# A change to a kernel

A Trainium2 kernel in raw Bass. Each change is traced through the code before it is run; then its result is given, and at the end why.

## The kernel

This version passes the check below. Parts that the changes do not touch are left out, as marked.

~~~python
from collections import namedtuple
from contextlib import ExitStack
import numpy as np
import concourse.bass as bass
import concourse.mybir as mybir
F32 = mybir.dt.float32
F32R = mybir.dt.float32r
I32 = mybir.dt.int32
ALU = mybir.AluOpType
ACT = mybir.ActivationFunctionType
P = 128
BANK = 512
BANKS = 8
HI, LO = 0, 1
# ... lines 15 to 25 left out
def build(nc, x, adj_t, w1, w2, w3, wg0, bg0, wg1, bg1, wih_t, whh_t, bih, bhh, out):
    B, N, F = x.shape
    H1, H2 = w1.shape[1], w2.shape[1]
    MT = N // P
    HALVES = N // BANK
    K2, K3 = H1 // P, H2 // P
    PAIRS = B // 2
    G4 = SKIPS * P
    assert F == P and HALVES == 2 and w3.shape[1] == F and wih_t.shape == (SKIPS, F, 4 * F)
    ctx = ExitStack()
    with ctx:
# ... lines 37 to 42 left out
        def sb(name, shape, dt, at=None):
            size = 4 * int(np.prod(shape[1:]))
            return nc.alloc_sbuf_tensor_at(name, shape, dt, offset=place(size) if at is None else at)
        KB = 1024
        adj_at = place(2 * MT * N * 4)
        adj = sb("adj", [P, 2, MT, N], F32R, adj_at)
        square = sb("square", [P, MT, N], F32, adj_at + MT * N * 4)
        xb_at = place(4 * B * N)
        xb = sb("xb", [P, B, MT, F], F32, xb_at)
        node = sb("node", [P, 2, N], F32R)
        big_at = place(32 * KB)
        y1 = sb("y1", [P, 2, N], F32R, big_at)
        h1 = sb("h1", [P, 2, MT, H1], F32R, big_at + 8 * KB)
        h2 = sb("h2", [P, 2, K3, N], F32R, big_at)
        adj_raw = sb("adj_raw", [P, MT, N], F32, big_at)
        lw = sb("lw", [P, 2, 2 * SKIPS - 1, G4], F32R, big_at)
        rowsum = sb("rowsum", [P, N], F32R, big_at + 28 * KB)
# ... lines 60 to 65 stand in the diff
        hs_at = r2_at + 8 * KB
        h0 = sb("h0", [P, 2, N], F32R, hs_at)
        r3_at = place(16 * KB)
        s3 = sb("s3", [P, 2, MT, 2, F], F32R, r3_at)
        w0_at = place(4 * 2 * (H1 + K2 * H2 + K3 * F))
        w1s = sb("w1s", [P, 2, H1], F32R, w0_at)
        w2s = sb("w2s", [P, 2, K2, H2], F32R, w0_at + 8 * H1)
        w3s = sb("w3s", [P, K3, 2, F], F32R, w0_at + 8 * (H1 + K2 * H2))
        lw_raw_at = place(4 * (2 * SKIPS - 1) * G4 + 64)
        lw_raw = sb("lw_raw", [P, 2 * SKIPS - 1, G4], F32, lw_raw_at)
        WIDE, NARROW = BANK + 2, 4 * RUN
        lstm_end = [r3_at]
        def lstm(name, shape, dt):
            at = lstm_end[0]
            lstm_end[0] += (4 * int(np.prod(shape[1:])) + 63) // 64 * 64
            return sb(name, shape, dt, at)
        ht = lstm("ht", [P, 2, N], F32R)
# ... lines 83 to 86 left out
        hstep = lstm("hstep", [P, 2, BANK], F32R)
        hstep_x = lstm("hstep_x", [P, 2, NARROW], F32R)
        assert lstm_end[0] <= lw_raw_at + 4 * (2 * SKIPS - 1) * G4 + 64
        lstm_end[0] = adj_at
        ht_last = lstm("ht_last", [P, 2, N], F32R)
# ... lines 92 to 95 left out
        hstep_last = lstm("hstep_last", [P, 2, BANK], F32R)
        assert lstm_end[0] <= adj_at + 2 * MT * N * 4
        hw_late = sb("hw_late", [P, 2, RUNS * PITCH], F32R, xb_at)
        OUT_BEFORE_LATE = 4
        assert 4 * 2 * RUNS * PITCH <= 3 * 4 * N
        wg_raw_at = place(2 * KB)
        wg_raw = sb("wg_raw", [P, 4, F], F32, wg_raw_at)
        wgs = sb("wgs", [P, 2, 2, F], F32R)
        cross_at = place(2 * KB)
        bparts = sb("bparts", [P, 2, 2, F], F32R, cross_at)
        bias0 = [sb("bias0_a", [P, BANK], F32, cross_at), sb("bias0_b", [P, BANK], F32, wg_raw_at)]
        brow = sb("brow", [P, 2, F], F32R)
        ident_f = sb("ident_f", [P, P], F32)
        ones = sb("ones", [P, P], F32R)
        lb_raw = sb("lb_raw", [P, 2, SKIPS * 4], F32)
        lb = sb("lb", [P, SKIPS * 4], F32)
        sel = sb("sel", [P, 4], F32)
        stats = sb("stats", [P, 16, 6], F32)
        mv = sb("mv", [P, 16, 2], F32)
        took_wait = sb("took_wait", [P, 2], F32)
        newton = sb("newton", [P, 3, 16], F32)
        assert top[0] <= nc.sbuf_usable_end
# ... lines 118 to 124 stand in the diff
        w0_in = sem("w0_in")
        lw_in = sem("lw_in")
        eye_set = sem("eye_set")
        const_set = sem("const_set")
        own = sem("own")
        ln_step = sem("ln_step")
        cell_step = sem("cell_step")
        sq_done = sem("sq_done")
        sq_act = sem("sq_act")
        adj_used = sem("adj_used")
        a_mm, a_hi, a_lo = sem("a_mm"), sem("a_hi"), sem("a_lo")
        a_ln = sem("a_ln")
        b_mm, b_hi, b_lo = sem("b_mm"), sem("b_hi"), sem("b_lo")
        acc_step = sem("acc_step")
        acc_hi, acc_lo = sem("acc_hi"), sem("acc_lo")
        sum_mm, sum_hi, sum_lo = sem("sum_mm"), sem("sum_hi"), sem("sum_lo")
        bias_mm, bias_set = sem("bias_mm"), sem("bias_set")
        bias_add = sem("bias_add")
        lw_hi, lw_lo = sem("lw_hi"), sem("lw_lo")
        gate_mm = sem("gate_mm")
        gate_act = sem("gate_act")
        cell_done = sem("cell_done")
        tanh_done = sem("tanh_done")
        h_done = sem("h_done")
        runs_set = sem("runs_set")
        fin_mm = sem("fin_mm")
        fin_add = sem("fin_add")
        shift_set = sem("shift_set")
        out_ready = sem("out_ready")
        half_ready = sem("half_ready")
        out_done = sem("out_done")
        A1, P1, A2, P2, P3, A3 = HALVES, MT * H1 // BANK, HALVES * K2, HALVES * K3, 2 * HALVES, MT // 2
        A_MM = A1 + P1 + A2 + P2 + P3
        A_LO = A_MM + 1
# ... lines 159 to 166 stand in the diff
        assert K3 == 4 and len(TAIL_UNITS) == P2 + P3
        def tail_unit(j, *unit):
            return j * A_MM + A1 + P1 + A2 + TAIL_UNITS.index(unit)
        assert A_MM_PAIR % BANKS == 0
        def a_lo_of(q):
            if q < 0:
                return a_lo_of(q + A_MM_PAIR) - A_LO_PAIR
            if q >= 2 * A_MM:
# ... lines 175 to 180 stand in the diff
        B_MM = 8
        GB = 6
        def splits(slot):
            return slot < B - 1
        def b_lo_of(slot, r):
            return r + 1 + (r >= 6 and splits(slot))
        Step = namedtuple("Step", "stream p s w0 n back held")
        WINDOWS = {1: BANK, 2: N // 2, 3: 4 * RUN, 4: 3 * RUN}
        X, Y, Z = 0, 1, 2
        def step(stream, p, s, w0=0, back=None, held=False):
            return Step(stream, p, s, w0, WINDOWS[p], (2 if stream == X else 1) if back is None else back, held)
        def finished_by(item, begun):
# ... lines 193 to 196 left out
        SLOT = [step(Y, 1, 0), ("stats", 3), ("adj_x", 0, 0, 8), ("ahead",), step(X, 3, 0),
                ("adj_x", 1, 0, 8), step(X, 3, 1), ("wg0", 0), ("wg0", 1), ("ahead",), step(X, 3, 2),
                ("adj_h", 0, 0, 4), ("adj_h", 0, 4, 8), ("ahead",), step(X, 4, 0), ("ahead",),
                step(Y, 1, 0, BANK), ("ahead",), step(X, 4, 1), ("ahead",), ("adj_h", 1, 0, 6),
# ... lines 201 to 203 left out
        DRAIN = [("adj_x", 0, 0, 4), step(Y, 1, 0, held=True), step(X, 3, 0), ("adj_x", 0, 4, 8),
                ("ahead",), ("adj_x", 1, 0, 4), step(Y, 1, 0, BANK), ("adj_x", 1, 4, 8),
# ... lines 206 to 209 left out
        LAST = [step(Z, 1, 0), step(Y, 3, 1, back=2, held=True), step(Z, 1, 0, BANK),
# ... lines 211 to 305 left out
        def span(u):
            return slice(0, u.n)
        def h_in(slot, back):
            return ht_last if slot - back == B - 1 else ht
        def runs_in(slot, back):
            return hw_last if slot - back == B - 1 else hw_late if slot - back == B - 2 else hw
        def full_in(slot, back):
            return hfull_last if slot - back == B - 1 else hfull_late if slot - back == B - 2 else hfull
# ... lines 314 to 327 left out
        def spread(of, first, rows):
            return bass.AP(tensor=of, offset=first, ap=[[int(np.prod(of.shape[1:])), P], *rows,
                                                        [1, PER_BLOCK], [PER_BLOCK, RUN]])
        def half_of_runs(part, odd):
            return part.rearrange("q (a b s v) -> q s b a v", a=PER_BLOCK, s=2, v=PITCH)[:, odd, :, :, 0:RUN]
        def loop_slot_steps_match():
            for slot in (LOOP0, LOOP0 + 1):
                for k in range(len(steps_of(slot))):
                    assert needs(slot, k) == needs(slot + 2, k)
        loop_slot_steps_match()
        def whh(p):
            return SKIPS + p - 2
        def f32(ap):
            return ap.bitcast(F32)
# ... lines 342 to 358 stand in the diff
            sp.dma_start(lb_raw[:, 0, :], bih).then_inc(lw_in, 16)
            sp.dma_start(lb_raw[:, 1, :], bhh).then_inc(lw_in, 16)
            sp.dma_start(lw_raw[:, 0:SKIPS, :], wih_t.rearrange("s f g -> f s g")).then_inc(lw_in, 16)
            sp.dma_start(lw_raw[:, SKIPS:, :], whh_t[1:].rearrange("s f g -> f s g")).then_inc(lw_in, 16)
            sp.wait_ge(a_mm, PAIRS * A_MM_PAIR - A3)
            for m in range(MT):
                sp.dma_start(adj_raw[:, m, :], adj_t[m * P:(m + 1) * P, :]).then_inc(adj_in[m], 16)
            with sp.Fori(0, B - 1) as b:
                sp.wait_ge(out_ready, b + 1)
                sp.dma_start(out[bass.ds(b, 1)].rearrange("b (t p) c -> p (b t) c", p=P),
                             xb[:, bass.ds(b, 1)].rearrange("p b t c -> p (b t) c")
                             ).then_inc(out_done, 16)
            for v, done in ((0, (out_ready, B)), (1, (half_ready, 1))):
                sp.wait_ge(*done)
                sp.dma_start(out[B - 1].rearrange("(t p) c -> p t c", p=P)[:, 4 * v:4 * v + 4, :],
                             xb[:, B - 1, 4 * v:4 * v + 4, :]).then_inc(out_done, 16)
            sp.wait_ge(out_done, 16 * (B + 1))
        @block.gpsimd
        def _(pool):
            nc.gpsimd.memset(ident_f[:], 1.0).then_inc(eye_set, 1)
            pool.wait_ge(eye_set, 1)
            nc.gpsimd.affine_select(out=ident_f[:], in_=ident_f[:], compare_op=ALU.is_equal, fill=0.0,
                                    base=0, pattern=[[-1, P]], channel_multiplier=1).then_inc(eye_set, 1)
            back = 1
            for slot in range(back, SLOTS):
                steps = steps_of(slot)
                ready = max(k for k, u in enumerate(steps) if u.p == 1 and u.back == back)
                if slot - back < B - 2:
                    ready = max([ready] + [k for k, u in enumerate(steps) if (u.p, u.s) == (4, 2)])
                if slot - back == B - 2:
                    pool.wait_ge(out_done, 16 * OUT_BEFORE_LATE)
                pool.wait_ge(h_done, AHEAD["unit"][slot] + ready + 1)
                of, to = h_in(slot, back), runs_in(slot, back)
                for i in (HI, LO):
                    last = nc.gpsimd.tensor_copy(half_of_runs(to[:, i, :], 0), f32(spread(of, i * N, [[N // 2, 2]])))
                last.then_inc(runs_set, 1)
        @block.tensor
        def _(pe):
            def product(dst, stat, mov, start, stop):
                pe.matmul(dst, stat(HI), mov(HI), start=start, stop=False)
                pe.matmul(dst, stat(HI), mov(LO), start=False, stop=False)
                return pe.matmul(dst, stat(LO), mov(HI), start=False, stop=stop)
            def adj_by(dst, src, half, m0=0, m1=MT, tile_ready=None):
                for m in range(m0, m1):
                    if tile_ready is not None:
                        tile_ready(m)
                    last = product(dst, lambda i: src(i, m),
                                   lambda i: adj[:, i, m, half * BANK:(half + 1) * BANK], m == 0, m == MT - 1)
# ... lines 407 to 441 stand in the diff
                            bank_free(q)
                            def x_tile(i, m):
                                return node[:, i, m * P:(m + 1) * P]
                            m0 = 0
                            if (j, half) == (1, 0):
                                m0 = MT // 2
                                adj_by(ps[:, q % BANKS, :], x_tile, half, 0, m0)
                                turn_half(0, 1)
                            adj_by(ps[:, q % BANKS, :], x_tile, half, m0).then_inc(a_mm, 1)
# ... lines 451 to 463 stand in the diff
                    for half in range(HALVES):
# ... lines 465 to 471 stand in the diff
                    y2_unit = h1_unit + P1
                    for what, half, g in TAIL_UNITS:
# ... lines 474 to 480 stand in the diff
                            last.then_inc(a_mm, 1)
# ... lines 482 to 488 stand in the diff
                        elif half == 0:
                            turn_half(j, half)
                        q += 1
# ... lines 492 to 498 stand in the diff
                        for t in range(2):
                            nt = (2 * u + t) * P
                            dst = ps[:, (q + u) % BANKS, 2 * t * F:(2 * t + 2) * F]
                            for a, b in ((HI, HI), (HI, LO), (LO, HI)):
                                last = pe.matmul(dst, adj[:, a, m, nt:nt + P],
                                                 s3[:, b, m, :, :].rearrange("p j c -> p (j c)"),
                                                 start=(m == 0 and t == 0 and (a, b) == (HI, HI)),
                                                 stop=(m == MT - 1 and a == LO), skip_group_check=True)
                        if m == MT - 1:
                            last.then_inc(a_mm, 1)
# ... lines 509 to 514 stand in the diff
            def bias_product(dst, stat, mov, start):
                return pe.matmul(dst, stat, mov, start=start, stop=True)
            def pe_slot(slot, turn):
                waited = [-1]
                def lo_reached(n):
                    if n > waited[0]:
                        waited[0] = n
                        pe.wait_ge(b_lo, ahead("lo", slot, turn, B_PRE + n))
                def bank_free(r):
                    if r >= 2:
                        lo_reached(b_lo_of(slot, r - 2))
                    elif slot == 0 and r == 1:
                        pe.wait_ge(a_lo, A_PRE + PAIRS * A_LO_PAIR)
                    elif slot >= 3:
                        pe.wait_ge(fin_add, ahead("fin", slot, turn, r - 1))
                def mm_unit(r):
                    return ps[:, GB + r % 2, :]
                if slot == 0:
                    pe.wait_ge(a_lo, A_PRE + PAIRS * A_LO_PAIR - 1)
                if 0 < slot < B:
                    lo_reached(0)
                k, gate, n_fin, begun = 0, 0, 0, False
                for item in items(slot):
                    if isinstance(item, Step) or item[0] == "ahead":
# ... lines 539 to 541 left out
                        if u.p == 1:
                            lo_reached(0)
                        names = gates_of(u.s)
                        reads = needs(slot, k)
                        def gate_bank(a):
                            return ps[:, (AHEAD["gate"][slot] + gate + a) % GB, 0:u.n]
# ... lines 548 to 574 left out
                    elif item[0] == "adj_x":
                        _, half, m0, m1 = item
# ... lines 577 to 584 left out
                    elif item[0] == "wg0":
# ... lines 586 to 588 left out
                        for t in range(4):
                            nt = (4 * v + t) * P
                            dst = mm_unit(2 + v)[:, t * F:(t + 1) * F]
# ... lines 592 to 594 left out
                    elif item[0] == "rowsum":
                        pe.wait_ge(acc_lo, 1)
                        pe.wait_ge(const_set, 1)
                        for half in range(HALVES):
                            cols = slice(half * BANK, (half + 1) * BANK)
# ... lines 600 to 611 left out
                    elif item[0] == "adj_h":
                        _, half, m0, m1 = item
                        if m0 == 0:
                            bank_free(4 + half)
                        def h_tile_ready(m):
                            lo_reached(b_lo_of(slot, 2 + m // 4))
                        last = adj_by(mm_unit(4 + half), lambda i, m: node[:, i, m * P:(m + 1) * P], half,
# ... lines 619 to 621 left out
                    elif item[0] == "wg1":
                        half = item[1]
                        bank_free(6 + half)
                        lo_reached(b_lo_of(slot, 4 + half))
                        cols = slice(half * BANK, (half + 1) * BANK)
                        product(mm_unit(half), lambda i: wgs[:, i, 1, :], lambda i: z[:, i, cols],
                                True, False)
                        bias_product(mm_unit(half), brow[:, 1, :], rowsum[:, cols], False).then_inc(b_mm, 1)
                    elif item[0] == "fin":
                        _, v, back = item
# ... lines 632 to 635 left out
                        if slot < B:
                            lo_reached(b_lo_of(slot, 6 + v))
                        else:
                            lo_reached(0)
                            pe.wait_ge(fin_add, ahead("fin", slot, turn, n_fin - 1))
                        for t in range(4):
                            at = (2 * v + t // 2) * OPEN_BLOCK + t % 2 * P
                            last = pe.transpose(mm_unit(v)[:, t * F:(t + 1) * F], full_in(slot, back)[:, at:at + P],
                                                ident_f[:])
                        last.then_inc(fin_mm, 1)
                        n_fin += 1
            slots(pe, pe_slot)
        @block.scalar
        def _(act):
            def x_hi(batch, done):
# ... lines 651 to 685 stand in the diff
                    for half in range(HALVES):
# ... lines 687 to 694 stand in the diff
                            hi_part(h2[:, HI, g, cols], ACT.Relu)
                        elif what == TURNED:
                            act.wait_ge(a_mm, mm0 + (q + 1))
                            nc.scalar.activation(
# ... lines 699 to 704 stand in the diff
                    act.wait_ge(adj_used, (PAIRS - 1) * (MT - 1) + (m + 1))
                else:
                    act.wait_ge(a_mm, PAIRS * A_MM_PAIR)
                nc.scalar.activation(adj[:, HI, m, :], adj_raw[:, m, :], ACT.Copy).then_inc(b_hi, 1)
            act.wait_ge(acc_step, ADDED - 1)
            nc.scalar.activation(h0[:, HI, :], tile_sum[:], ACT.Copy).then_inc(acc_hi, 1)
            def act_slot(slot, turn):
                def hi_part(r, dst, func):
                    act.wait_ge(b_mm, ahead("mm", slot, turn, r + 1))
                    nc.scalar.activation(dst, ps[:, GB + r % 2, :], func).then_inc(b_hi, 1)
                k, gate, begun, n_ended = 0, 0, [], 0
                for item in items(slot):
                    if isinstance(item, Step):
# ... lines 718 to 720 left out
                        if back is not None:
                            act.wait_ge(h_done, ahead("unit", slot, turn, k - back + 1))
                        for g in gates_of(u.s):
                            act.wait_ge(gate_mm, ahead("gate", slot, turn, gate + 1))
                            col = (u.p - 1) * 4 + g
                            nc.scalar.activation(gates_in(u.stream)[:, g, at],
                                                 ps[:, (AHEAD["gate"][slot] + gate) % GB, 0:u.n],
# ... lines 728 to 737 left out
                    if item[0] == "weights":
                        act.wait_ge(lw_in, 16 * 8)
                        act.wait_ge(b_lo, MT)
                        for i in range(LW):
                            nc.scalar.activation(lw[:, HI, i, :], lw_raw[:, i, :], ACT.Copy).then_inc(lw_hi, 1)
                    cols = None if len(item) == 1 else slice(item[1] * BANK, (item[1] + 1) * BANK)
                    if item[0] == "adj_x" and item[3] == MT:
                        hi_part(item[1], z[:, HI, cols], ACT.Copy)
                    elif item[0] == "rowsum":
                        act.wait_ge(sum_mm, 1)
                        nc.scalar.activation(h0[:, HI, :], ps[:, 0:2, :].rearrange("p a c -> p (a c)"),
                                             ACT.Copy).then_inc(sum_hi, 1)
                    elif item[0] == "bias":
                        act.wait_ge(bias_mm, 1)
                        for v in range(2):
                            nc.scalar.activation(bias0[v][:], ps[:, v, :], ACT.Copy).then_inc(bias_set, 1)
                    elif item[0] == "wg0":
                        act.wait_ge(bias_add, ahead("bias", slot, turn, item[1] + 1))
                        nc.scalar.activation(node[:, HI, cols], ps[:, GB + item[1], :], ACT.Relu).then_inc(b_hi, 1)
# ... lines 757 to 769 left out
        def _(dve):
            def lo_part(dst, src, hi, done):
                nc.vector.tensor_tensor(dst, src, f32(hi), ALU.subtract).then_inc(done, 1)
# ... lines 773 to 777 left out
            def x_lo(batch, done):
                src = xb[:, batch:batch + 1] if isinstance(batch, int) else xb[:, bass.ds(batch, 1)]
                lo_part(node[:, LO, :], src.rearrange("p b t c -> p (b t c)"), node[:, HI, :], done)
# ... lines 781 to 785 left out
            def group_stats(groups, at, rows_last=None):
# ... lines 787 to 789 left out
                for g, _ in groups:
# ... lines 791 to 804 left out
                for i in range(NEWTON):
                    dve.wait_ge(ln_step, at + (5 + 3 * i))
                    nc.vector.scalar_tensor_tensor(out=t, in0=y, scalar=-0.5, in1=v, op0=ALU.mult,
                                                   op1=ALU.mult).then_inc(ln_step, 1)
                    dve.wait_ge(ln_step, at + (5 + 3 * i + 1))
                    nc.vector.tensor_tensor(t, t, y, ALU.mult).then_inc(ln_step, 1)
                    dve.wait_ge(ln_step, at + (5 + 3 * i + 2))
                    nc.vector.scalar_tensor_tensor(out=y, in0=t, scalar=1.5, in1=y, op0=ALU.add,
                                                   op1=ALU.mult).then_inc(ln_step, 1)
            def scale_rows(groups, at, done):
                dve.wait_ge(ln_step, at + LN_STEPS)
                for g, rows in groups:
# ... lines 817 to 838 stand in the diff
                    w3s[:, :, HI, :], a_lo)
            def pair(it, first=False):
                if not first:
# ... lines 842 to 861 stand in the diff
                                h1[:, HI, 2 * u:2 * u + 2, :].rearrange("p t g -> p (t g)"), a_lo)
                        q, n_hi = q + 1, n_hi + 1
                    if j == 0 and not first:
                        scale_rows(pair_rows(it - 1), (it - 1) * LN_STEPS, a_ln)
                    for half in range(HALVES):
                        for k in range(K2):
                            hi_ready()
# ... lines 869 to 884 stand in the diff
                            hi_ready()
                            hi = s3[:, HI, 4 * half:4 * half + 4, j, :]
                            lo_part(s3[:, LO, 4 * half:4 * half + 4, j, :], bank().rearrange("p (t c) -> p t c", t=4),
                                    hi, a_lo)
                        q, n_hi = q + 1, n_hi + 1
            def pair_sums(it):
                for u in range(A3):
                    q = 2 * A_MM + u
                    dve.wait_ge(a_mm, it * A_MM_PAIR + (q + 1))
                    rows = xb[:, pick(it * 2, 2), 2 * u:2 * u + 2, :]
                    nc.vector.tensor_tensor(rows, rows, ps[:, q % BANKS, :].rearrange(
                        "p (t j c) -> p j t c", t=2, j=2), ALU.add).then_inc(a_lo, 1)
            def pair_rows(it):
                return [(MT * j + t, xb[:, pick(it * 2 + j, 1), t, :].rearrange("p b c -> p (b c)"))
                        for j in range(2) for t in range(MT)]
            def pair_stats(it):
                dve.wait_ge(a_lo, it * A_LO_PAIR + (A_PRE + A_LO_PAIR))
                group_stats(pair_rows(it), it * LN_STEPS)
            pair(0, first=True)
# ... lines 904 to 912 left out
            nc.vector.tensor_tensor(wgs[:, LO, :, :], wg_raw[:, 0:2, :], f32(wgs[:, HI, :, :]), ALU.subtract)
            nc.vector.tensor_tensor(bparts[:, LO, :, :], wg_raw[:, 2:4, :], f32(bparts[:, HI, :, :]),
# ... lines 915 to 918 left out
            nc.vector.scalar_tensor_tensor(out=brow[:].rearrange("p a c -> p (a c)"),
                                           in0=f32(bparts[:, LO, :, :]).rearrange("p a c -> p (a c)"),
# ... lines 921 to 926 left out
            for m in range(MT):
                for n in range(1 if m == 0 else m + 2, min(m + 3, ADDED)):
                    dve.wait_ge(adj_in[n], 32)
# ... lines 930 to 940 left out
            def dve_slot(slot, turn):
                def hi_ready(n):
                    dve.wait_ge(b_hi, ahead("lo", slot, turn, B_PRE + n))
# ... lines 944 to 948 left out
                for item in items(slot):
                    if isinstance(item, Step):
# ... lines 951 to 966 left out
                        for v in finished_by(u, begun):
# ... lines 968 to 979 left out
                            if v.s < v.p - 1:
                                to = hstep_in(v.stream)[:, :, span(v)]
                                hi, lo = to[:, HI], to[:, LO]
                            elif v.p == 1:
# ... lines 984 to 986 left out
                                hi, lo = to[:, HI], to[:, LO]
                            elif v.p == 2:
                                hi, lo = (half_of_runs(runs_in(slot, v.back)[:, i, :], 1) for i in (HI, LO))
                                h = spread(gates_in(v.stream), GO * WIDE, [[N // BLOCKS, 2]])
                            else:
                                hi, lo = (runs_in(slot, v.back)[:, i, :].rearrange(
                                    "q (w s v) -> q s w v", s=3, v=PITCH)[:, 2, :, 0:RUN] for i in (HI, LO))
                                h = h.rearrange("q (w v) -> q w v", v=RUN)
                            nc.vector.tensor_copy(hi, h).then_inc(cell_step, 1)
# ... lines 996 to 998 left out
                            if (v.p, v.s) == (3, 2):
                                dve.wait_ge(h_done, ahead("unit", slot, turn, n_ended))
                                hi, lo = (f32(runs_in(slot, v.back)[:, i, :]).rearrange(
# ... lines 1002 to 1015 left out
                    cols = None if len(item) == 1 else slice(item[1] * BANK, (item[1] + 1) * BANK)
# ... lines 1017 to 1046 left out
                    elif item[0] == "fin":
                        _, v, back = item
# ... lines 1049 to 1051 left out
                        nc.vector.tensor_tensor(rows, rows, ps[:, GB + v, :], ALU.add).then_inc(fin_add, 1)
# ... lines 1053 to 1106 left out
~~~

## The check

Each version is built for the chip and then run in the instruction-level simulator with its race detector on. The run must end, and the outputs must be finite and agree with the reference within bounds. A version can fail by a data race, a semaphore race, a deadlock, NaN or inf, wrong values, a read of memory that it has not written, or a refusal by the build. The simulator fills memory that was never written with NaN and refuses most reads of bytes that still belong to an earlier tile.

## Change 1, to the kernel above

~~~diff
--- before.py
+++ after.py
@@ -60,6 +60,8 @@
         r2_at = place(16 * KB)
         y2 = sb("y2", [P, 2, K2, N], F32R, r2_at)
         s3t = sb("s3t", [P, N], F32, r2_at)
+        node_b = sb("node_b", [P, 2, N], F32R, r2_at + 8 * KB)
+        assert 4 * (H1 + K2 * H2 + K3 * F) <= 8 * KB
         w0_raw = sb("w0_raw", [P, H1 + K2 * H2 + K3 * F], F32, r2_at)
         tile_sum = sb("tile_sum", [P, N], F32, r2_at + 4 * N)
         z = sb("z", [P, 2, N], F32R, r2_at)
@@ -118,7 +120,8 @@
         ps = ctx.enter_context(nc.psum_tensor("ps", [P, BANKS, BANK], F32))
         def sem(name):
             return ctx.enter_context(nc.semaphore(name))
-        x0_in = sem("x0_in")
+        x0_in, x1_in = sem("x0_in"), sem("x1_in")
+        adj0_left_in = sem("adj0_left_in")
         xr_in = sem("xr_in")
         adj_in = [sem(f"adj_in{m}") for m in range(MT)]
         w1_in = sem("w1_in")
@@ -159,8 +162,12 @@
         A_MM_PAIR, A_LO_PAIR = 2 * A_MM + A3, 2 * A_LO + A3
         A_HI = A_LO - HALVES
         A_HI_PAIR = 2 * A_HI
-        A_PRE = 1 + MT + 2
-        W1_AT = 5
+        PRE = ["adj0 left", "x0 first", "adj0 right", "x0 rest", "adj1", "x1", "adj2", "adj3", "adj4", "w1", "adj5",
+               "adj6", "adj7", "w2 w3"]
+        X_FIRST = 2
+        A_PRE = len(PRE) - 1
+        def prepared(name):
+            return PRE.index(name) + 1
         H2_UNIT, S3_UNIT, TURNED = 0, 1, 2
         TAIL_UNITS = ([(H2_UNIT, 0, g) for g in range(K3)] + [(H2_UNIT, 1, 0), (H2_UNIT, 1, 1), (S3_UNIT, 0, 0), (H2_UNIT, 1, 2), (H2_UNIT, 1, 3),
                       (TURNED, 0, 0), (S3_UNIT, 1, 0), (TURNED, 1, 0)])
@@ -175,6 +182,12 @@
                 return 2 * A_LO + (q - 2 * A_MM) + 1
             j, r = divmod(q, A_MM)
             return j * A_LO + r + 1 + (r >= A1 + P1 + A2)
+        def a_lo_of_first(q):
+            if q < 0:
+                return 0
+            if q >= A_MM + A1:
+                return a_lo_of(q)
+            return q - A_MM + A1 + 2 if q >= A_MM else q + 2 + (A1 if q >= A1 else 0)
         LW = 2 * SKIPS - 1
         B_PRE = MT
         ADDED = 7
@@ -342,17 +355,23 @@
         block = ctx.enter_context(nc.Block())
         @block.sync
         def _(sp):
-            for m in range(MT):
+            x0 = x[0].rearrange("(t p) c -> p t c", p=P)
+            for half, landed in ((0, adj0_left_in), (1, adj_in[0])):
+                cols = slice(half * BANK, (half + 1) * BANK)
+                tiles = slice(0, X_FIRST) if half == 0 else slice(X_FIRST, MT)
+                sp.dma_start(square[:, 0, cols], adj_t[0:P, cols]).then_inc(landed, 16)
+                sp.dma_start(xb[:, 0, tiles], x0[:, tiles]).then_inc(x0_in, 16)
+            for m in range(1, MT):
+                sp.dma_start(square[:, m, :], adj_t[m * P:(m + 1) * P, :]).then_inc(adj_in[m], 16)
                 if m == 1:
-                    sp.dma_start(xb[:, 0], x[0].rearrange("(t p) c -> p t c", p=P)).then_inc(x0_in, 16)
-                if m == W1_AT:
+                    sp.dma_start(xb[:, 1], x[1].rearrange("(t p) c -> p t c", p=P)).then_inc(x1_in, 16)
+                if m == 4:
                     sp.dma_start(w0_raw[:, 0:H1], w1).then_inc(w1_in, 16)
-                sp.dma_start(square[:, m, :], adj_t[m * P:(m + 1) * P, :]).then_inc(adj_in[m], 16)
             sp.dma_start(w0_raw[:, H1:H1 + K2 * H2].rearrange("p (k g) -> p k g", k=K2),
                          w2.rearrange("(k p) g -> p k g", p=P)).then_inc(w0_in, 16)
             sp.dma_start(w0_raw[:, H1 + K2 * H2:].rearrange("p (k g) -> p k g", k=K3),
                          w3.rearrange("(k p) g -> p k g", p=P)).then_inc(w0_in, 16)
-            for b in range(1, B):
+            for b in range(2, B):
                 sp.dma_start(xb[:, b], x[b].rearrange("(t p) c -> p t c", p=P)).then_inc(xr_in, 16)
             for k, small in enumerate((wg0, wg1, bg0, bg1)):
                 sp.dma_start(wg_raw[:, k, :], small).then_inc(lw_in, 16)
@@ -407,35 +426,49 @@
                 return last
             def pair_products(it, first=False):
                 waited = [-A_PRE]
+                lo_of = a_lo_of_first if first else a_lo_of
                 def lo_reached(n):
                     if n > waited[0]:
                         waited[0] = n
                         pe.wait_ge(a_lo, it * A_LO_PAIR + (A_PRE + n))
                 def bank_free(q):
-                    lo_reached(a_lo_of(q - BANKS))
+                    if first and q < A_MM and q % BANKS in (A_MM % BANKS, A_MM % BANKS + 1):
+                        lo_reached(lo_of(A_MM + q % BANKS - A_MM % BANKS))
+                    elif first and A_MM <= q - BANKS < A_MM + A1:
+                        lo_reached(lo_of(q - 2 * BANKS))
+                    else:
+                        lo_reached(lo_of(q - BANKS))
                 def turn_half(j, half):
                     q = tail_unit(j, TURNED, half, 0)
                     bank_free(q)
-                    lo_reached(a_lo_of(tail_unit(j, S3_UNIT, half, 0)))
+                    lo_reached(lo_of(tail_unit(j, S3_UNIT, half, 0)))
                     for t in range(4):
                         nt = (4 * half + t) * P
                         last = pe.transpose(ps[:, q % BANKS, t * F:(t + 1) * F], s3t[:, nt:nt + P], ident_f[:])
                     last.then_inc(a_mm, 1)
                 for j in range(2):
                     q = j * A_MM
-                    if j == 1:
+                    if j == 1 and not first:
                         lo_reached(a_lo_of(A1 + P1 + A2 - 1) + 1)
-                    elif first:
-                        lo_reached(1 - A_PRE)
-                    if first and j == 0:
-                        for m in range(MT):
-                            lo_reached(1 + (m + 1) + (m >= W1_AT) - A_PRE)
+                    if first:
+                        def prepared_by_now(name):
+                            lo_reached(prepared(name) - A_PRE)
+                        def both_halves(of, q0, m):
                             for half in range(HALVES):
-                                last = product(ps[:, half, :], lambda i: node[:, i, m * P:(m + 1) * P],
+                                if m == 0:
+                                    prepared_by_now(("adj0 left", "adj0 right")[half])
+                                last = product(ps[:, (q0 + half) % BANKS, :], lambda i: of[:, i, m * P:(m + 1) * P],
                                                lambda i: adj[:, i, m, half * BANK:(half + 1) * BANK],
                                                m == 0, m == MT - 1)
                                 if m == MT - 1:
                                     last.then_inc(a_mm, 1)
+                        for m in range(MT) if j == 0 else ():
+                            prepared_by_now("x0 first" if m == 0 else f"adj{m}")
+                            both_halves(node, 0, m)
+                            if m > 0:
+                                prepared_by_now("x1")
+                                for n in range(0 if m == 1 else m, m + 1):
+                                    both_halves(node_b, A_MM, n)
                         q += HALVES
                     else:
                         for half in range(HALVES):
@@ -451,13 +484,16 @@
                             q += 1
                     lo_reached(0)
                     per = BANK // H1
+                    y_in = node if first and j == 1 else y1
                     for u in range(P1):
                         bank_free(q)
-                        lo_reached(a_lo_of(j * A_MM + u * per * P // BANK))
+                        lo_reached(lo_of(j * A_MM + u * per * P // BANK))
                         for t in range(per):
                             nt = (u * per + t) * P
+                            if first and (j, u, t) == (1, 0, per - 1):
+                                turn_half(0, 1)
                             last = product(ps[:, q % BANKS, t * H1:(t + 1) * H1],
-                                           lambda i: y1[:, i, nt:nt + P], lambda i: w1s[:, i, :], True, True)
+                                           lambda i: y_in[:, i, nt:nt + P], lambda i: w1s[:, i, :], True, True)
                         last.then_inc(a_mm, 1)
                         q += 1
                     h1_unit = j * A_MM + A1
@@ -465,7 +501,7 @@
                         for k in range(K2):
                             bank_free(q)
                             def h1_ready(m):
-                                lo_reached(a_lo_of(h1_unit + m // per))
+                                lo_reached(lo_of(h1_unit + m // per))
                             adj_by(ps[:, q % BANKS, :], lambda i, m: h1[:, i, m, k * P:(k + 1) * P], half,
                                    tile_ready=h1_ready if half == 0 and k == 0 else None).then_inc(a_mm, 1)
                             q += 1
@@ -474,7 +510,7 @@
                         cols = slice(half * BANK, (half + 1) * BANK)
                         if what == H2_UNIT:
                             bank_free(q)
-                            lo_reached(a_lo_of(y2_unit + (half + 1) * K2 - 1))
+                            lo_reached(lo_of(y2_unit + (half + 1) * K2 - 1))
                             for k in range(K2):
                                 last = product(ps[:, q % BANKS, :], lambda i: w2s[:, i, k, g * P:(g + 1) * P],
                                                lambda i: y2[:, i, k, cols], k == 0, k == K2 - 1)
@@ -482,7 +518,7 @@
                         elif what == S3_UNIT:
                             bank_free(q)
                             for k in range(K3):
-                                lo_reached(a_lo_of(tail_unit(j, H2_UNIT, half, k)))
+                                lo_reached(lo_of(tail_unit(j, H2_UNIT, half, k)))
                                 last = product(ps[:, q % BANKS, :], lambda i: w3s[:, k, i, :],
                                                lambda i: h2[:, i, k, cols], k == 0, k == K3 - 1)
                             last.then_inc(a_mm, 1)
@@ -492,7 +528,7 @@
                 for m in range(MT):
                     if m == 1:
                         turn_half(1, 1)
-                    lo_reached(a_lo_of(tail_unit(1, TURNED, m // 4, 0)))
+                    lo_reached(lo_of(tail_unit(1, TURNED, m // 4, 0)))
                     for u in range(A3):
                         if m == 0:
                             bank_free(q + u)
@@ -509,6 +545,8 @@
                     if m < MT - 1:
                         last.then_inc(adj_used, 1)
             pe.wait_ge(eye_set, 2)
+            for _ in range(24):
+                pe.transpose(ps[:, BANKS - 3, 0:P], ident_f[:], ident_f[:])
             pair_products(0, first=True)
             with pe.Fori(1, PAIRS) as it:
                 pair_products(it)
@@ -651,35 +689,55 @@
                 src = xb[:, batch:batch + 1] if isinstance(batch, int) else xb[:, bass.ds(batch, 1)]
                 nc.scalar.activation(node[:, HI, :], src.rearrange("p b t c -> p (b t c)"),
                                      ACT.Copy).then_inc(done, 1)
+            def adj_hi(m, cols, squared):
+                if squared is None:
+                    nc.scalar.activation(square[:, m, cols], square[:, m, cols], ACT.Square).then_inc(sq_act, 1)
+                    act.wait_ge(sq_act, m // 2 + 1 + (m > 0))
+                else:
+                    act.wait_ge(sq_done, squared)
+                nc.scalar.activation(adj[:, HI, m, cols], square[:, m, cols], ACT.Copy).then_inc(a_hi, 1)
+            def x_part_hi(dst, src):
+                nc.scalar.activation(dst, src.rearrange("p t c -> p (t c)"), ACT.Copy).then_inc(a_hi, 1)
+            adj_hi(0, slice(0, BANK), 1)
             act.wait_ge(x0_in, 16)
-            nc.scalar.activation(node[:, HI, :], xb[:, 0].rearrange("p t c -> p (t c)"),
-                                 ACT.Copy).then_inc(a_hi, 1)
-            for m in range(MT):
-                if m == W1_AT:
+            x_part_hi(node[:, HI, 0:X_FIRST * P], xb[:, 0, 0:X_FIRST])
+            act.wait_ge(adj_in[0], 16)
+            adj_hi(0, slice(BANK, N), None)
+            act.wait_ge(x0_in, 32)
+            x_part_hi(node[:, HI, X_FIRST * P:], xb[:, 0, X_FIRST:])
+            for m in range(1, MT):
+                if m % 2:
+                    act.wait_ge(adj_in[m], 16)
+                adj_hi(m, slice(0, N), None if m % 2 else m // 2 + 1)
+                if m == 1:
+                    act.wait_ge(x1_in, 16)
+                    x_part_hi(node_b[:, HI, :], xb[:, 1])
+                if m == 4:
                     act.wait_ge(w1_in, 16)
                     nc.scalar.activation(w1s[:, HI, :], w0_raw[:, 0:H1], ACT.Copy).then_inc(a_hi, 1)
-                if m % 2:
-                    act.wait_ge(adj_in[m], 16)
-                    nc.scalar.activation(square[:, m, :], square[:, m, :], ACT.Square).then_inc(sq_act, 1)
-                    act.wait_ge(sq_act, m // 2 + 1)
-                else:
-                    act.wait_ge(sq_done, m // 2 + 1)
-                nc.scalar.activation(adj[:, HI, m, :], square[:, m, :], ACT.Copy).then_inc(a_hi, 1)
             act.wait_ge(w0_in, 32)
             nc.scalar.activation(w2s[:, HI, :, :].rearrange("p k g -> p (k g)"), w0_raw[:, H1:H1 + K2 * H2],
                                  ACT.Copy)
             nc.scalar.activation(w3s[:, :, HI, :], w0_raw[:, H1 + K2 * H2:].rearrange("p (k g) -> p k g", k=K3),
                                  ACT.Copy).then_inc(a_hi, 1)
-            with act.Fori(0, PAIRS) as it:
+            def pair(it, first=False):
                 for j in range(2):
                     mm0 = it * A_MM_PAIR + j * A_MM
                     q = 0
+                    after_a1 = mm0 + (A1 if first and j == 0 else 0)
                     def hi_part(dst, func):
                         act.wait_ge(a_mm, mm0 + (q + 1))
                         nc.scalar.activation(dst, ps[:, (j * A_MM + q) % BANKS, :], func).then_inc(a_hi, 1)
-                    for half in range(HALVES):
+                    for half in range(HALVES) if not first or j == 0 else ():
                         hi_part(y1[:, HI, half * BANK:(half + 1) * BANK], ACT.Copy)
                         q += 1
+                    if first and j == 0:
+                        for half in range(HALVES):
+                            act.wait_ge(a_mm, A1 + half + 1)
+                            nc.scalar.activation(node[:, HI, half * BANK:(half + 1) * BANK],
+                                                 ps[:, (A_MM + half) % BANKS, :], ACT.Copy).then_inc(a_hi, 1)
+                    mm0 = after_a1
+                    q = A1
                     for u in range(P1):
                         hi_part(h1[:, HI, 2 * u:2 * u + 2, :].rearrange("p t g -> p (t g)"), ACT.Relu)
                         q += 1
@@ -687,8 +745,9 @@
                         for k in range(K2):
                             hi_part(y2[:, HI, k, half * BANK:(half + 1) * BANK], ACT.Copy)
                             q += 1
-                    act.wait_ge(xr_in, 16 * (B - 1))
-                    x_hi((it * 2 + (j + 1)) % B, a_hi)
+                    if not first or j == 1:
+                        act.wait_ge(xr_in, 16 * (B - 2))
+                        x_hi((it * 2 + (j + 1)) % B, a_hi)
                     for what, half, g in TAIL_UNITS:
                         cols = slice(half * BANK, (half + 1) * BANK)
                         if what == H2_UNIT:
@@ -699,6 +758,9 @@
                                 s3[:, HI, 4 * half:4 * half + 4, j, :], ps[:, (j * A_MM + q) % BANKS, :].rearrange(
                                     "p (t c) -> p t c", t=4), ACT.Copy).then_inc(a_hi, 1)
                         q += 1
+            pair(0, first=True)
+            with act.Fori(1, PAIRS) as it:
+                pair(it)
             for m in range(MT):
                 act.wait_ge(adj_in[m], 32)
                 if m < MT - 1:
@@ -817,22 +879,37 @@
                     last = nc.vector.tensor_scalar(rows, rows, mv[:, g, 0:1], newton[:, 1, g:g + 1],
                                                    ALU.subtract, ALU.mult)
                 last.then_inc(done, 1)
-            def square_tile(m):
-                dve.wait_ge(adj_in[m], 16)
-                nc.vector.tensor_tensor(square[:, m, :], square[:, m, :], square[:, m, :],
+            def square_part(landed, m, cols):
+                dve.wait_ge(landed, 16)
+                nc.vector.tensor_tensor(square[:, m, cols], square[:, m, cols], square[:, m, cols],
                                         ALU.mult).then_inc(sq_done, 1)
-            square_tile(0)
-            dve.wait_ge(a_hi, 1)
-            lo_part(node[:, LO, :], xb[:, 0].rearrange("p t c -> p (t c)"), node[:, HI, :], a_lo)
-            for m in range(MT):
+            def adj_lo(m, cols):
+                lo_part(adj[:, LO, m, cols], square[:, m, cols], adj[:, HI, m, cols], a_lo)
+            def x_part_lo(dst, src, hi):
+                lo_part(dst, src.rearrange("p t c -> p (t c)"), hi, a_lo)
+            left, right = slice(0, BANK), slice(BANK, N)
+            tail = slice(X_FIRST * P, N)
+            square_part(adj0_left_in, 0, left)
+            dve.wait_ge(a_hi, prepared("adj0 left"))
+            adj_lo(0, left)
+            dve.wait_ge(a_hi, prepared("x0 first"))
+            x_part_lo(node[:, LO, 0:X_FIRST * P], xb[:, 0, 0:X_FIRST], node[:, HI, 0:X_FIRST * P])
+            dve.wait_ge(a_hi, prepared("adj0 right"))
+            adj_lo(0, right)
+            dve.wait_ge(a_hi, prepared("x0 rest"))
+            x_part_lo(node[:, LO, tail], xb[:, 0, X_FIRST:], node[:, HI, tail])
+            for m in range(1, MT):
                 if m % 2 and m + 1 < MT:
-                    square_tile(m + 1)
-                if m == W1_AT:
-                    dve.wait_ge(a_hi, 1 + m + 1)
+                    square_part(adj_in[m + 1], m + 1, slice(0, N))
+                dve.wait_ge(a_hi, prepared(f"adj{m}"))
+                adj_lo(m, slice(0, N))
+                if m == 1:
+                    dve.wait_ge(a_hi, prepared("x1"))
+                    x_part_lo(node_b[:, LO, :], xb[:, 1], node_b[:, HI, :])
+                if m == 4:
+                    dve.wait_ge(a_hi, prepared("w1"))
                     lo_part(w1s[:, LO, :], w0_raw[:, 0:H1], w1s[:, HI, :], a_lo)
-                dve.wait_ge(a_hi, 1 + (m + 1) + (m >= W1_AT))
-                lo_part(adj[:, LO, m, :], square[:, m, :], adj[:, HI, m, :], a_lo)
-            dve.wait_ge(a_hi, A_PRE)
+            dve.wait_ge(a_hi, prepared("w2 w3"))
             nc.vector.tensor_tensor(w2s[:, LO, :, :].rearrange("p k g -> p (k g)"), w0_raw[:, H1:H1 + K2 * H2],
                                     f32(w2s[:, HI, :, :]).rearrange("p k g -> p (k g)"), ALU.subtract)
             lo_part(w3s[:, :, LO, :], w0_raw[:, H1 + K2 * H2:].rearrange("p (k g) -> p k g", k=K3),
@@ -842,20 +919,28 @@
                     pair_sums(it - 1)
                     pair_stats(it - 1)
                 for j in range(2):
-                    hi0 = it * A_HI_PAIR + (A_PRE + j * A_HI)
+                    hi0 = it * A_HI_PAIR + (A_PRE + j * A_HI) + (first and j == 0)
                     q = 0
                     n_hi = 0
                     def bank():
                         return ps[:, (j * A_MM + q) % BANKS, :]
                     def hi_ready():
                         dve.wait_ge(a_hi, hi0 + (n_hi + 1))
-                    for half in range(HALVES):
+                    for half in range(HALVES) if not first or j == 0 else ():
                         hi_ready()
                         cols = slice(half * BANK, (half + 1) * BANK)
                         lo_part(y1[:, LO, cols], bank(), y1[:, HI, cols], a_lo)
                         q, n_hi = q + 1, n_hi + 1
                         if half == 0 and j == 0 and not first:
                             inverse_root(pair_rows(it - 1), (it - 1) * LN_STEPS)
+                    if first and j == 0:
+                        for half in range(HALVES):
+                            hi_ready()
+                            cols = slice(half * BANK, (half + 1) * BANK)
+                            lo_part(node[:, LO, cols], ps[:, (A_MM + half) % BANKS, :], node[:, HI, cols], a_lo)
+                            n_hi += 1
+                    elif first:
+                        q, n_hi = A1, A1
                     for u in range(P1):
                         hi_ready()
                         lo_relu(h1[:, LO, 2 * u:2 * u + 2, :].rearrange("p t g -> p (t g)"), bank(),
@@ -869,16 +954,17 @@
                             cols = slice(half * BANK, (half + 1) * BANK)
                             lo_part(y2[:, LO, k, cols], bank(), y2[:, HI, k, cols], a_lo)
                             q, n_hi = q + 1, n_hi + 1
-                    hi_ready()
-                    x_lo((it * 2 + (j + 1)) % B, a_lo)
-                    n_hi += 1
+                    if not first or j == 1:
+                        hi_ready()
+                        x_lo((it * 2 + (j + 1)) % B, a_lo)
+                        n_hi += 1
                     for what, half, g in TAIL_UNITS:
                         cols = slice(half * BANK, (half + 1) * BANK)
                         if what == H2_UNIT:
                             hi_ready()
                             lo_relu(h2[:, LO, g, cols], bank(), h2[:, HI, g, cols], a_lo)
                         elif what == S3_UNIT:
-                            dve.wait_ge(a_mm, it * A_MM_PAIR + (j * A_MM + q + 1))
+                            dve.wait_ge(a_mm, it * A_MM_PAIR + (j * A_MM + q + 1 + (A1 if first and j == 0 else 0)))
                             nc.vector.tensor_copy(s3t[:, cols], bank()).then_inc(a_lo, 1)
                             n_hi -= 1
                         else:
~~~

### Trace

1. Hunks in order.
 - SBUF: adds `node_b` at `r2_at + 8 * KB`, with an assert.
 - Semaphores: `x0_in, x1_in`, `adj0_left_in`.
 - Constants: `PRE`, `X_FIRST = 2`, `A_PRE = len(PRE) - 1`, `prepared`; helper `a_lo_of_first`.
 - Sync: adj tile 0 and x0 each load as two DMAs, x[1] gets its own semaphore, and `xr_in` covers batches 2 up.
 - Tensor: batches 0 and 1 interleave over banks 0, 1, 6, 7; new `bank_free`, moved `turn_half(0, 1)`, 24 warm-up transposes in bank 5.
 - Scalar: preparation reordered, pair 0 peeled, second-batch product into `node`.
 - Vector: mirrors this, with new `a_hi` offsets.

2. Shapes. With N = 1024, MT = 8, K3 = 4, H1 = 256 and H2 = 512 (fitting `K2 = 2`): A1 = 2, P1 = 4, A2 = 4, P2 = 8, P3 = 4, A3 = 4. So A_MM = 22, A_MM_PAIR = 48, A_LO_PAIR = 50, A_HI_PAIR = 42. `PRE` has 14 names and A_PRE = 13. The lines that define H1's value are not printed; these values satisfy the printed asserts.

3. Does `node_b` overlap live data? It is 2·1024·4 = 8192 bytes, filling the second half of the 16 KiB at `r2_at`. `w0_raw` takes 4·1792 = 7168 bytes, below it. `y2` overlaps `node_b`, but the first y2 write by the scalar engine waits for `a_mm` 2 + 7 = 9, and the last read of `node_b` ends at count 4. `h0` is written far later. Closed.

4. Do the `a_hi` totals agree? Preparation gives 14. Pair 0, j = 0: y1 2, node 2, h1 4, y2 4, tail 10 = 22, ending at 36. In j = 1: 4 + 4 + 1 + 10 = 19, ending at 55 = 13 + 42. The vector side has `hi0` = 13 + 0 + 1 = 14 for j = 0, first wait 15. For j = 1 it is 13 + 21 = 34 with n_hi = 2, first wait 37. Both match.

5. Do the `a_lo` totals agree? 14 + (4 + 4 + 4 + 12) = 38 after j = 0, then 4 + 4 + 1 + 12 = 21 gives 59, and four pair sums give 63 = 13 + 50. `a_lo_of_first(0)` = 2 means 15; q = 22 gives 4, or 17, the third evacuation; q = 2 gives 6, or 19; q = 21 gives 25, or 38; q = 24 gives 26, or 39; q = 44 gives 47, or 60. All right.

6. Is bank 6 or 7 reused early? For q = 6, `lo_of(A_MM + q % BANKS - A_MM % BANKS)` is lo_of(22) = 4, the batch 1 evacuation. At q = 14 the same branch again asks only for 4, although the bank's last user was q = 6, needing 10. That unit is (H2_UNIT, 1, 0), and before its matmul comes `lo_reached(lo_of(y2_unit + (half + 1) * K2 - 1))` = lo_of(9) = 13. Since 13 ≥ 10, and 11 for q = 15, the bank is free. For q = 30, `lo_of(q - 2 * BANKS)` is lo_of(14), the true previous user. q = 24 uses lo_of(16), also right.

7. `a_mm` order and `turn_half(0, 1)`. The order is batch 0 (2), batch 1 (4), P1 (8), A2 (12), tail to S3 half 1 at 23, turned half 1 at 24, P1 of j = 1 at 25. Scalar waits: `A1 + half + 1` = 3 and 4; q = 2 gives 2 + 3 = 5; q = 21 gives 24; j = 1 starts at 22 + 3 = 25. The vector wait for q = 20 is 0 + 21 + 2 = 23. The transpose needs lo_of(20) = 24, or 37, which follows count 23; no cycle. It writes bank 5 in the middle of a unit in bank 0, a different bank.

8. Who holds the second y1? `y_in` is `node` in j = 1. The scalar engine overwrites `node` after `a_mm` 3, when the in-order tensor engine has finished the batch 0 reads. `x_hi` is skipped for j = 0, and in j = 1 it comes after P1 and A2. `h1` of j = 1 overwrites h2 only after count 25, past both S3 units. Closed.

9. Preparation order. Scalar and vector both emit the `PRE` order. `sq_act` waits are 1, 2, 3, 4, 5 for m = 0 right, 1, 3, 5, 7; `sq_done` waits are 1, 2, 3, 4. Tensor needs 2, then 1 and 3 at m = 0, 5 for adj1, 6 for x1, 7 for adj2. Tile 1 of x0 lies inside X_FIRST. Each name is ready before its read, if the loads have landed.

10. Have they landed? Sync issues without any wait between:
 `sp.dma_start(xb[:, 0, tiles], x0[:, tiles]).then_inc(x0_in, 16)` for tiles 0–1, then the same line for tiles 2–7. Both add to `x0_in`. The scalar engine does `act.wait_ge(x0_in, 16)` and reads `xb[:, 0, 0:X_FIRST]`, and only later waits for 32. Can the second DMA supply part of those 16? The Trainium skill, on DMA, says that a transfer's increments come from up to 16 engines finishing independently, that completion is not FIFO per issuing engine, and that two DMAs in flight on one semaphore can let a wait pass before the first has landed.

11. Does anything hold the second load back? Between the two x0 loads on sync stands only `sp.dma_start(square[:, 0, cols], ...)` for the right half, with no `wait_ge`. Nor does the scalar engine's earlier wait help: `adj_hi(0, slice(0, BANK), 1)` follows `sq_done`, hence `adj0_left_in`, which says nothing of either x0 load. So the value 16 can be met by either DMA or a mixture. The wait at 32 is the full count and is sound.

12. Do other waits share this? `xr_in` is awaited at 16·(B − 2), its full count. `w0_in` at 32 is full. `adj_in[0]` gets 16 from the right half and another 16 only after sync waits on `a_mm`. `w1_in`, `x1_in` and `adj0_left_in` each have one DMA. Only `x0_in` at 16 is an intermediate count with a second increment unordered against it.

13. The warm-up transposes read `ident_f` after `eye_set` 2 and write bank 5, next used by the same engine at q = 5 with a start flag. Harmless.

14. Weighing. Counts, banks and aliases close. The fault is `act.wait_ge(x0_in, 16)`: different increments can meet it. The stale read of xb tiles 0–1 would be its consequence, but the ambiguous wait is on every schedule. The doubt is whether the detector treats two DMAs of one queue as ordered; by the documented completion rule they are not. The forecast is a semaphore race.

Verdict before the run: it fails with a semaphore race (chance of passing: 24 in 100).

### Result

The version failed with a semaphore race.

~~~text
SemaphoreRace: Activation (I-4209) waits for semaphore $100 x0_in >= 16, which can be met by SP (I-104) (incremented it to 16) and also by SP (I-106) (incremented it to 32): on hardware the wait may pass after either.
~~~

## Trying a fix

Steps 10 to 12 found this fault: I-4209 is the Activation wait for `x0_in` >= 16, and I-104 and I-106 are the two SP loads raising it to 16 and 32. The repair gives tiles 0 to 1 their own semaphore; a barrier would delay the second load.

~~~diff
--- before.py
+++ after.py
@@ -121,5 +121,5 @@
         def sem(name):
             return ctx.enter_context(nc.semaphore(name))
-        x0_in, x1_in = sem("x0_in"), sem("x1_in")
+        x0_first_in, x0_in, x1_in = sem("x0_first_in"), sem("x0_in"), sem("x1_in")
         adj0_left_in = sem("adj0_left_in")
         xr_in = sem("xr_in")
@@ -361,5 +361,5 @@
                 tiles = slice(0, X_FIRST) if half == 0 else slice(X_FIRST, MT)
                 sp.dma_start(square[:, 0, cols], adj_t[0:P, cols]).then_inc(landed, 16)
-                sp.dma_start(xb[:, 0, tiles], x0[:, tiles]).then_inc(x0_in, 16)
+                sp.dma_start(xb[:, 0, tiles], x0[:, tiles]).then_inc((x0_first_in, x0_in)[half], 16)
             for m in range(1, MT):
                 sp.dma_start(square[:, m, :], adj_t[m * P:(m + 1) * P, :]).then_inc(adj_in[m], 16)
@@ -700,9 +700,9 @@
                 nc.scalar.activation(dst, src.rearrange("p t c -> p (t c)"), ACT.Copy).then_inc(a_hi, 1)
             adj_hi(0, slice(0, BANK), 1)
-            act.wait_ge(x0_in, 16)
+            act.wait_ge(x0_first_in, 16)
             x_part_hi(node[:, HI, 0:X_FIRST * P], xb[:, 0, 0:X_FIRST])
             act.wait_ge(adj_in[0], 16)
             adj_hi(0, slice(BANK, N), None)
-            act.wait_ge(x0_in, 32)
+            act.wait_ge(x0_in, 16)
             x_part_hi(node[:, HI, X_FIRST * P:], xb[:, 0, X_FIRST:])
             for m in range(1, MT):
~~~

Each of the two semaphores now receives one increment of 16, so each Activation wait names exactly one load, and the vector reads of `xb[:, 0]` follow through `a_hi`. No count in `PRE` or `a_lo` moves. One semaphore more is allocated, likely within the limit. The larger risk is a second fault in the interleaved first pair that this message hid; its counts and aliases close in the trace. Chance of passing: 88 in 100.

The patched version passed the check.

The run confirms the split of `x0_in`: it passed, though the patched version was not run on a chip. The patch cures the fault, since each wait at 16 now counts all that its semaphore receives. It adds no order between the loads and gives up no overlap, only one more semaphore. A first wait raised to 32 would also mend it, but would hold tiles 0–1 for the later load.

## Why change 1 failed

The deciding rule comes from the Trainium skill on DMA: up to 16 engines each add their own increment, so with two DMAs in flight on one semaphore the sum can reach 16 before the first has landed. In the kernel before the change `x0_in` had a single DMA, and 16 was its full count. A chip would be at risk of reading unlanded `xb` bytes; for this kernel that is not run.

The trace in hindsight. Steps 10 and 11 decided it, and they hold. Step 2 took H1 and H2 as fitting values, since the input lines are not printed, and the counts in steps 3 to 8 rest on them. Step 12 does not list `pool.wait_ge(out_done, 16 * OUT_BEFORE_LATE)`, an unchanged line whose ordering the printed lines do not settle; the kernel before the change has it and passed, and so did the patched version. The failing result settles step 14's doubt for this wait: the detector does not treat the two SP loads' increments of `x0_in` as ordered. The trace named no second fault, and the patched version showed none.

To carry over. When a change splits one load into several DMAs on the same semaphore, check every wait below the full sum: unless something holds the later DMA's increments back until that wait has passed, or until the increments that the wait counts have all arrived, they can help meet it. The part can then be given its own semaphore, or the wait can ask for the full sum, or the later DMA can be held back in one of these ways.
